# A change to a kernel

A Trainium2 kernel in raw Bass. Each change is traced through the code before it is run; then its result is given, and at the end why.

## The inputs

From the reference program:

~~~python
kernel_name = 'mk_recurrent_d2_jaxref_r8_1ae5a8'
~~~

The reference program's inputs, by name, type and shape:

~~~text
L0_attn_x: float32 [4, 1024, 256]
L0_attn_wq: float32 [256, 256]
L0_attn_wk: float32 [256, 256]
L0_attn_wv: float32 [256, 256]
L0_attn_wo: float32 [256, 256]
L0_ffn_w1: float32 [704, 256]
L0_ffn_w2: float32 [704, 256]
L0_ffn_w3: float32 [256, 704]
L1_attn_W_attn: float32 [256, 768]
L1_attn_b_attn: float32 [768]
L1_attn_W_proj: float32 [256, 256]
L1_attn_b_proj: float32 [256]
L1_ffn_w_gate: float32 [256, 1024]
L1_ffn_w_up: float32 [256, 1024]
L1_ffn_w_down: float32 [1024, 256]
~~~

## The kernel

This version passes the check below. Parts that the changes do not touch are left out, as marked.

~~~python
from contextlib import ExitStack
import concourse.bass as bass
from concourse import mybir
F32 = mybir.dt.float32
F32R = mybir.dt.float32r
BF16 = mybir.dt.bfloat16
ALU = mybir.AluOpType
ACT = mybir.ActivationFunctionType
AX = mybir.AxisListType
P = 128
BANK = 512
B, T, D = 4, 1024, 256
HEADS, DH = 16, 16
KI = D // P
TILES = T // P
HG = 4
GROUPS = HEADS // HG
HC = P // DH
VW = 32
HID = (704, 1024)
EPS_LN = 1e-5
NEG = -1e30
LOWEST = -3e38
SPLITS = 96
# ... lines 25 to 30 left out
S_QB, S_KB, S_VB, S_PB = 0, KI, 2 * KI, 2 * KI + D
S_END = 2 * KI + 2 * D
BASE = 512
# ... lines 34 to 56 left out
def ternary_weights(nc, name, raw_dram, width, out, pieces, floor, eps, count, gammas):
    with ExitStack() as ctx:
# ... lines 59 to 69 left out
        half = ctx.enter_context(nc.sbuf_tensor(f"{name}_half", [P, 2, n], F32))
# ... lines 71 to 107 left out
def layer_norm_dve(nc, dve, k, sems, bufs):
    x_loaded, bn_done, stats_done, rstd_done, xn_done, stood_alone, xn_free = sems
    x_in, xn, bn, mv, var_eps, rstd = bufs
    dve.wait_ge(x_loaded, BASE + (k + 1) * 16)
    for i in range(4):
        nc.vector.bn_stats(bn[:, i], x_in[:, i]).then_inc(bn_done, 1)
    for i in range(4):
        if i == 0:
            dve.wait_ge(bn_done, BASE + k * 4 + 4)
            dve.sem_inc(stood_alone, 1)
        nc.vector.bn_aggr(mv[:, i], bn[:, i]).then_inc(stats_done, 1)
    dve.wait_ge(stats_done, BASE + k * 5 + 4)
    nc.vector.tensor_scalar(var_eps[:], mv[:, :, 1], EPS_LN, None, ALU.add).then_inc(stats_done, 1)
    dve.wait_ge(rstd_done, BASE + k + 1)
    dve.wait_ge(xn_free[0], BASE + xn_free[1])
    for i in range(4):
        ins = nc.vector.tensor_scalar(xn[:, i], x_in[:, i], mv[:, i, 0:1], rstd[:, i:i + 1],
                                      ALU.subtract, ALU.mult)
    ins.then_inc(xn_done, 1)
def ffn_pass(nc, known, layer, x_dram, g_dram, w_up_parts, w_down_parts, gammas, consts):
    sparse = layer == 1
    NCH = 4 if sparse else 3
    BLOCKS = B * T // BANK
    BT = BANK // P
# ... lines 132 to 134 left out
    with ExitStack() as ctx:
# ... lines 136 to 138 left out
        def sem(nm):
            counts.append(semaphore(nc, known, f"ffn_{nm}"))
            return counts[-1]
        x_in = sb("x_in", [P, BT, D], F32)
        xn = sb("xn", [P, BT, D], F32)
        bn = sb("bn", [P, BT, 6], F32)
        mv = sb("mv", [P, BT, 2], F32)
        var_eps = sb("var_eps", [P, BT], F32)
        rstd = sb("rstd", [P, BT], F32)
# ... lines 148 to 160 left out
        ps_xT = ctx.enter_context(nc.psum_tensor(f"f{layer}_ps_xT", [P, KI, BANK], F32))
        ps_down = ctx.enter_context(nc.psum_tensor(f"f{layer}_ps_down", [P, 2, BANK], F32))
        x_loaded, bn_done, stats_done, rstd_done, xn_done = (
            sem("x_loaded"), sem("bn_done"), sem("stats_done"), sem("rstd_done"), sem("xn_done"))
        half_set, stood_alone = sem("half_set"), sem("stood_alone")
        turned, xT_high, xT_ready = sem("turned"), sem("xT_high"), sem("xT_ready")
# ... lines 167 to 176 left out
        def rows(v, k):
            return v[bass.ds(k, 1)].rearrange("o p i d -> p (o i) d")
# ... lines 179 to 200 left out
            def inverse_deviation(k):
                pool.wait_ge(stats_done, BASE + k * 5 + 5)
                nc.gpsimd.tensor_tensor(rstd[:], var_eps[:], minus_half[:], ALU.pow).then_inc(rstd_done, 1)
# ... lines 204 to 282 left out
        ln_sems = (x_loaded, bn_done, stats_done, rstd_done, xn_done, stood_alone)
        ln_bufs = (x_in, xn, bn, mv, var_eps, rstd)
        @block.vector
        def _(dve):
            def norm(k):
                layer_norm_dve(nc, dve, k, ln_sems + ((xT_ready, k * KI),), ln_bufs)
            def low_xT(k):
                for ki in range(KI):
                    dve.wait_ge(xT_high, BASE + k * KI + ki + 1)
                    nc.vector.tensor_tensor(xT[1][:, ki], ps_xT[:, ki], xT[0][:, ki].bitcast(F32),
                                            ALU.subtract).then_inc(xT_ready, 1)
# ... lines 294 to 353 left out
        def _(pe):
            def turn(k):
                for ki in range(KI):
                    if ki == 0:
                        pe.wait_ge(xn_done, BASE + k + 1)
                    pe.wait_ge(xT_ready, BASE + (k - 1) * KI + ki + 1)
                    for i in range(BT):
                        ins = nc.tensor.transpose(ps_xT[:, ki, i * P:(i + 1) * P], xn[:, i, ki * P:(ki + 1) * P], ident)
                    ins.then_inc(turned, 1)
            def up(k, half):
                for m in range(NCH):
# ... lines 365 to 368 left out
                    for which, taken, full in ((0, gate_taken, gate_full), (1, hid_done, up_full)):
                        pe.wait_ge(taken, BASE + n - 1)
                        out = ps_up[0:w, 2 * n_par(half, m) + which]
                        for ki in range(KI):
                            for c, (wp, xp) in enumerate(passes):
                                ins = nc.tensor.matmul(out, w_up_parts[wp][:, which, ki, half * NCH + m, 0:w],
# ... lines 375 to 377 left out
            def down(k, half):
# ... lines 379 to 382 left out
                for i in range(BT):
                    for m in range(NCH):
                        w = MEMB[half * NCH + m]
                        for c, (wp, hp) in enumerate(passes):
                            ins = nc.tensor.matmul(
# ... lines 388 to 392 left out
                ins.then_inc(down_done, 1)
            turn(0)
            up(0, 0)
            up(0, 1)
            with pe.Fori(1, BLOCKS) as k:
                turn(k)
                down(k - 1, 0)
                up(k, 0)
                down(k - 1, 1)
                up(k, 1)
            down(BLOCKS - 1, 0)
# ... lines 404 to 411 stand in the diff
PROJECT = [[("q", c, 0), ("q", c, 1), ("k", c, 0), ("k", c, 1), ("v", c, 0), ("v", c, 1)] for c in range(KI)]
NORM = [("x", u, ki) for u in range(2) for ki in range(KI)]
OUTS = [("o", 2), ("o", 3)]
TURN_SLOT, BACK_SLOT, HIGH_SLOT = 22, 26, 29
BEHIND = 16
# ... lines 417 to 423 stand in the diff
            at[g][40] = ("m", (g + 1) % GROUPS)
# ... lines 425 to 444 stand in the diff
    HT = TILES // 2
    RP = 12
    BLKS = BANK // VW
    NE, NM = 3, 3
    with ExitStack() as ctx:
        def sb(nm, shape, dt):
            return ctx.enter_context(nc.sbuf_tensor(f"a{layer}_{nm}", shape, dt))
        def ps(nm, n):
            return ctx.enter_context(nc.psum_tensor(f"a{layer}_{nm}", [P, n, BANK], F32))
        counts = []
        def sem(nm):
            counts.append(semaphore(nc, known, f"att_{nm}"))
            return counts[-1]
        x_in = sb("x_in", [P, HT, D], F32)
        bn = sb("bn", [P, HT, 6], F32)
        mv = sb("mv", [P, HT, 2], F32)
        var_eps = sb("var_eps", [P, HT], F32)
        rstd = sb("rstd", [P, HT], F32)
        minus_half = sb("minus_half", [P, HT], F32)
        xT = [sb(f"xT{i}", [P, KI, T], F32R) for i in range(2)]
        qk = sb("qk", [P, 2, BANK], F32)
        rest = sb("rest", [P, 2, BANK], F32)
        parts = sb("parts", [P, 2, 3, T], BF16)
        q_stack = sb("q_stack", [P, HEADS, T], BF16)
        k_stack = sb("k_stack", [P, HEADS, T], BF16)
        v = sb("v", [P, TILES, HEADS, VW], F32)
        max_in = sb("max_in", [P, 2, 2, HG, TILES], F32)
# ... lines 472 to 483 left out
        x_old = sb("x_old", [P, 4, D], F32)
# ... lines 485 to 490 left out
        x_loaded, bn_done, stats_done, rstd_done, xn_done = (
            sem("x_loaded"), sem("bn_done"), sem("stats_done"), sem("rstd_done"), sem("xn_done"))
        const_set, dve_set, stood_alone = sem("const_set"), sem("dve_set"), sem("stood_alone")
        small_full = sem("small_full")
        xT_high, xT_ready = sem("xT_high"), sem("xT_ready")
        qk_ready, high_done, rest_done, mid_done, low_done = (
            sem("qk_ready"), sem("high_done"), sem("rest_done"), sem("mid_done"), sem("low_done"))
        parts_stored, stack_loaded, v_ready = sem("parts_stored"), sem("stack_loaded"), sem("v_ready")
        max_full, max_taken = sem("max_full"), sem("max_taken")
        neg_step = sem("neg_step")
        max_step, max_split, maxT_ready, maxT_loaded = sem("max_step"), sem("max_split"), sem("maxT_ready"), sem("maxT_loaded")
        masked = sem("masked")
        exp_full, exp_done, pv_done = sem("exp_full"), sem("exp_done"), sem("pv_done")
        pv_turned, inverted, pair_done, turned_back = sem("pv_turned"), sem("inverted"), sem("pair_done"), sem("turned_back")
        attn_high, attn_ready = sem("attn_high"), sem("attn_ready")
        ends_loaded = [sem("ends_loaded_even"), sem("ends_loaded_odd")]
        s_done, gated, x_added, out_stored = (
            sem("s_done"), sem("gated"), sem("x_added"), sem("out_stored"))
        block = ctx.enter_context(nc.Block())
        ident = consts[:, C_IDENT:C_IDENT + P]
        x_half = x_dram.rearrange("(k i p) d -> k p i d", i=HT, p=P)
        x_pair = x_dram.rearrange("(k i p) d -> k p i d", i=2, p=P)
        g_pair = g_dram.rearrange("(k i p) d -> k p i d", i=2, p=P)
        out_pair = out_dram.rearrange("(k i p) d -> k p i d", i=2, p=P)
        def rows(view, k):
            return view[bass.ds(k, 1)].rearrange("o p i d -> p (o i) d")
        def pair_of(buf, i):
# ... lines 518 to 530 stand in the diff
            return group_no(b, g) * len(STEPS) + s
        def lead_tile(g, n):
            groups, tile = (1, n + LEAD) if n + LEAD < SLOTS else (2, n + LEAD - SLOTS)
            return (g + groups) // GROUPS, (g + groups) % GROUPS, tile
        def width(t, j):
            start = max(j * P, t * BANK)
            return start, (t + 1) * BANK - start
        @block.sync
        def _(sp):
            for s in counts:
                sp.sem_inc(s, BASE)
            def load_x(b, u):
                sp.wait_ge(xT_ready, BASE + (b * 2 + u) * KI)
                sp.dma_start(x_in[:], rows(x_half, b * 2 + u)).then_inc(x_loaded, 16)
            def stack(b, c):
                sp.wait_ge(low_done, BASE + (b * KI + c) * 4 + 4)
                sp.wait_ge(stack_loaded, BASE + (b * KI + c - 1) * 192)
                sp.dma_start(stack_dram[c].rearrange("q w p t -> p q w t"), parts[:]).then_inc(parts_stored, 16)
                sp.wait_ge(parts_stored, BASE + (b * KI + c + 1) * 16)
                sp.wait_ge(pv_done, BASE + step_no(b - 1, 2 * c + 1, len(STEPS) - 1) + 1)
                for s in range(SPLITS // DH):
                    for dst, w, which in ((q_stack, 0, Q_PARTS[s]), (k_stack, 1, K_PARTS[s])):
                        sp.dma_start(dst[s * DH:(s + 1) * DH, c * HC:(c + 1) * HC, :],
                                     stack_dram[c, w, which].rearrange("(h d) t -> d h t", d=DH)).then_inc(stack_loaded, 16)
            def load_max(b, g):
                if g == 0:
                    sp.wait_ge(const_set, BASE + CONSTS_SET)
                sp.wait_ge(maxT_ready, BASE + group_no(b, g) + 1)
                for h in range(HG):
                    sp.dma_start(q_stack[MAX_AT:P, g * HG + h, :],
                                 maxT[h * MAXROWS:(h + 1) * MAXROWS, :]).then_inc(maxT_loaded, 16)
            def load_ends(b, i):
                sp.wait_ge(out_stored, BASE + (b * 4 + i - 1) * 16)
                sp.dma_start(pair_of(x_old, i), rows(x_pair, b * 4 + i)).then_inc(ends_loaded[i % 2], 16)
                sp.dma_start(pair_of(g_in, i), rows(g_pair, b * 4 + i)).then_inc(ends_loaded[i % 2], 16)
# ... lines 566 to 606 stand in the diff
            def rest_of(b, c, n):
                no = (b * KI + c) * 4 + n
                w, cols = n // 2, slice((n % 2) * BANK, (n % 2 + 1) * BANK)
                pool.wait_ge(high_done, BASE + no + 1)
                pool.wait_ge(low_done, BASE + no - 1)
                nc.gpsimd.tensor_tensor(rest[:, n % 2], qk[:, n % 2], parts[:, w, 0, cols],
                                        ALU.subtract).then_inc(rest_done, 1)
            def low_part(b, c, n):
                no = (b * KI + c) * 4 + n
                w, cols = n // 2, slice((n % 2) * BANK, (n % 2 + 1) * BANK)
                pool.wait_ge(mid_done, BASE + no + 1)
                nc.gpsimd.tensor_tensor(parts[:, w, 2, cols], rest[:, n % 2], parts[:, w, 1, cols],
                                        ALU.subtract).then_inc(low_done, 1)
            zero = pool.to_reg(0.0)
            def mask(b, g, s):
                at = s * HG % RP
                pool.wait_ge(exp_done, BASE + step_no(b, g, s) * HG + HG)
# ... lines 624 to 641 left out
            def normalise(b, g, t):
                no = group_no(b, g) * 2 + t
                pool.wait_ge(inverted, BASE + no + 1)
                pool.wait_ge(turned_back, BASE + (b * KI + g // 2) * 2 + t - 1)
                nc.gpsimd.tensor_tensor(pair[:, t, :, g % 2], turned[:, :, 0:DH],
                                        inverse[:].unsqueeze(2).broadcast_to([P, BLKS, DH]),
                                        ALU.mult).then_inc(pair_done, 1)
            def low_attention(b, c, t):
                no = (b * KI + c) * 2 + t
                pool.wait_ge(attn_high, BASE + no + 1)
                cols = slice(t * BANK, (t + 1) * BANK)
                nc.gpsimd.tensor_tensor(attn[1][:, c, cols], attn_raw[:], attn[0][:, c, cols].bitcast(F32),
                                        ALU.subtract).then_inc(attn_ready, 1)
            def add(b, i):
                no = b * 4 + i
                pool.wait_ge(ends_loaded[i % 2], BASE + (b * 2 + i // 2 + 1) * 32)
                pool.wait_ge(s_done, BASE + no + 1)
                gate, new = flat(pair_of(g_in, i)), flat(pair_of(x_old, i))
# ... lines 660 to 703 stand in the diff
                act.wait_ge(small_full, BASE + small_count(sec, it, ("x", u, ki)))
                nc.scalar.activation(xT[0][:, ki, u * BANK:(u + 1) * BANK], ps_small[:, 0],
                                     ACT.Copy).then_inc(xT_high, 1)
            def take_qk(sec, it, b, what, c, u):
                n = (2 if what == "k" else 0) + u
                no = (b * KI + c) * 4 + n
                act.wait_ge(small_full, BASE + small_count(sec, it, (what, c, u)))
                act.wait_ge(rest_done, BASE + no - 1)
                scale, bias = 1.0, 0.0
                if what == "q":
                    scale = s_qscale if layer == 0 else DH ** -0.5
                if biased:
                    at = (S_QB if what == "q" else S_KB) + c
                    bias = small[:, at:at + 1]
                nc.scalar.activation(qk[:, n % 2], ps_small[:, 0], ACT.Identity, scale=scale, bias=bias).then_inc(qk_ready, 1)
# ... lines 719 to 723 left out
            def middle_part(b, c, n):
                no = (b * KI + c) * 4 + n
# ... lines 726 to 728 left out
            def take_v(sec, it, b, c, u):
# ... lines 730 to 732 left out
                dst = v[:, u * HT:(u + 1) * HT, c * HC:(c + 1) * HC, 0:DH]
                src = ps_small[:, 0].rearrange("p (i h d) -> p i h d", i=HT, d=DH)
                nc.scalar.activation(dst, src, ACT.Copy).then_inc(v_ready, 1)
            def take_max(sec, it, b, g):
                act.wait_ge(small_full, BASE + small_count(sec, it, ("m", g)))
                act.wait_ge(maxT_loaded, BASE + group_no(b, g) * 64)
                src = ps_small[0:HG * MAXROWS, 0].bitcast(BF16)
                nc.scalar.activation(maxT[:], src, ACT.Copy).then_inc(maxT_ready, 1)
            def high_attention(b, c, t):
                act.wait_ge(turned_back, BASE + (b * KI + c) * 2 + t + 1)
                act.wait_ge(s_done, BASE + b * 4)
                nc.scalar.activation(attn[0][:, c, t * BANK:(t + 1) * BANK], attn_raw[:], ACT.Copy).then_inc(attn_high, 1)
            def exponential(b, g, n):
                s, h = n // HG, n % HG
                no = step_no(b, g, s) * HG + h
                _, w = width(*STEPS[s])
# ... lines 749 to 769 stand in the diff
                    take_xT(sec, it, b, key[1], key[2])
                elif kind in "qk":
                    take_qk(sec, it, b, kind, key[1], key[2])
                elif kind == "v" and not biased:
# ... lines 774 to 797 stand in the diff
                cols = slice(u * BANK, (u + 1) * BANK)
                nc.vector.tensor_tensor(xT[1][:, ki, cols], ps_small[:, 0], xT[0][:, ki, cols].bitcast(F32),
                                        ALU.subtract).then_inc(xT_ready, 1)
            def take_v(sec, it, b, c, u):
                dve.wait_ge(small_full, BASE + small_count(sec, it, ("v", c, u)))
                dve.wait_ge(pv_done, BASE + step_no(b - 1, 2 * c + 1, len(STEPS) - 1) + 1)
                dst = v[:, u * HT:(u + 1) * HT, c * HC:(c + 1) * HC, 0:DH]
                src = ps_small[:, 0].rearrange("p (i h d) -> p i h d", i=HT, d=DH)
                for i in range(HT):
                    bias = small[:, S_VB + c * P:S_VB + (c + 1) * P].rearrange("p (h d) -> p h d", d=DH)
                    ins = nc.vector.tensor_tensor(dst[:, i], src[:, i], bias, ALU.add)
                ins.then_inc(v_ready, 1)
            def maximum(b, g, tile):
                no = group_no(b, g) * SLOTS + tile
# ... lines 812 to 832 left out
            def turn(b, g, t):
                no = group_no(b, g) * 2 + t
                dve.wait_ge(pv_done, BASE + step_no(b, g, 3 if t == 0 else 11) + 1)
                dve.wait_ge(pair_done, BASE + no)
                nc.vector.transpose(turned[:].rearrange("p k c -> p (k c)"), ps_pv[:, 0]).then_inc(pv_turned, 1)
                dve.wait_ge(pv_turned, BASE + no + 1)
                nc.vector.reciprocal(inverse[:], turned[:, :, DH]).then_inc(inverted, 1)
            def turn_back(b, c, t):
                dve.wait_ge(pair_done, BASE + group_no(b, 2 * c + 1) * 2 + t + 1)
                dve.wait_ge(attn_ready, BASE + (b * KI + c) * 2 + t)
                nc.vector.transpose(attn_raw[:], pair[:, t].rearrange("p k e d -> p (k e d)")).then_inc(turned_back, 1)
            def scale_out(sec, it, b, i):
                no = b * 4 + i
                dve.wait_ge(small_full, BASE + small_count(sec, it, ("o", i)))
                dve.wait_ge(gated, BASE + no - 1)
                out = s_scaled[:, i % 2]
                if biased:
                    bias = small[:, S_PB:S_PB + D]
                    for j in range(2):
                        ins = nc.vector.tensor_tensor(out[:, j * D:(j + 1) * D], ps_small[:, 0, j * D:(j + 1) * D],
                                                      bias, ALU.add)
                    ins.then_inc(s_done, 1)
                else:
                    nc.vector.tensor_scalar(out, ps_small[:, 0], gammas[:, 5:6], None, ALU.mult).then_inc(s_done, 1)
            def small_item(sec, it, key, b):
                kind = key[0]
                if kind == "x":
                    low_xT(sec, it, b, key[1], key[2])
                elif kind == "v" and biased:
# ... lines 862 to 907 stand in the diff
            def taken(item, b):
                kind = item[0]
                if kind == "x":
                    return xT_ready, (b * 2 + item[1]) * KI + item[2] + 1
                if kind in "qk":
                    return high_done, (b * KI + item[1]) * 4 + (2 if kind == "k" else 0) + item[2] + 1
                if kind == "v":
                    return v_ready, (b * KI + item[1]) * 2 + item[2] + 1
                if kind == "m":
                    return maxT_ready, group_no(b, item[1]) + 1
                return s_done, b * 4 + item[1] + 1
            def project(b, what, c, u):
                pe.wait_ge(xT_ready, BASE + (b + 1) * 2 * KI)
                for ki in range(KI):
                    for n, (wp, xp) in enumerate(passes):
                        ins = nc.tensor.matmul(out, w_parts[wp][:, "qk".index(what), ki, c * P:(c + 1) * P],
# ... lines 924 to 926 left out
            def values(c, u):
                for i in range(HT):
                    tile = slice((u * HT + i) * P, (u * HT + i + 1) * P)
                    for ki in range(KI):
                        for n, (wp, xp) in enumerate(passes):
                            ins = nc.tensor.matmul(out[:, i * P:(i + 1) * P], xT[xp][:, ki, tile],
# ... lines 933 to 936 left out
            def turn_x(b, u, ki):
                pe.wait_ge(xn_done, BASE + b * 2 + u + 1)
                for i in range(HT):
                    ins = nc.tensor.transpose(out[:, i * P:(i + 1) * P], x_in[:, i, ki * P:(ki + 1) * P], ident)
                ins.then_inc(small_full, 1)
            def turn_max(b, g):
                pe.wait_ge(max_split, BASE + group_no(b, g) + 1)
                to = out[0:HG * MAXROWS].bitcast(BF16)
                for i in range(TILES):
                    ins = nc.tensor.transpose(to[:, i * P:(i + 1) * P],
# ... lines 947 to 958 left out
            def small_item(item, b, before):
                for it, bb in before:
                    s, count = taken(it, bb)
                    pe.wait_ge(s, BASE + count)
                kind = item[0]
                if kind == "x":
                    turn_x(b, item[1], item[2])
                elif kind in "qk":
                    project(b, kind, item[1], item[2])
                elif kind == "v":
                    values(item[1], item[2])
                elif kind == "m":
                    turn_max(b, item[1])
                else:
                    project_out(b, item[1])
            def max_tile(b, g, tile):
                no = group_no(b, g) * SLOTS + tile
# ... lines 976 to 984 left out
            def scores(b, g, n):
# ... lines 986 to 989 left out
                no = step_no(b, g, s) * HG + h
# ... lines 991 to 993 left out
                nc.tensor.matmul(ps_exp[:, n % NE, 0:w], k_stack[:, head, j * P:(j + 1) * P],
                                 q_stack[:, head, q0:q0 + w], start=True, stop=True).then_inc(exp_full, 1)
            def weigh(b, g, s):
                t, j = STEPS[s]
                q0, w = width(t, j)
                first, last = s in (0, 4), s in (3, len(STEPS) - 1)
                if s in DIAGONAL:
                    pe.wait_ge(masked, BASE + group_no(b, g) * len(DIAGONAL) + DIAGONAL.index(s) + 1)
                else:
                    pe.wait_ge(exp_done, BASE + step_no(b, g, s) * HG + HG)
                if first:
                    pe.wait_ge(pv_turned, BASE + group_no(b, g) * 2 + t)
                    if t == 0:
                        pe.wait_ge(v_ready, BASE + (b * KI + g // 2 + 1) * 2)
                for h in range(HG):
                    ins = nc.tensor.matmul(ps_pv[h * VW:(h + 1) * VW, 0, q0 - t * BANK:q0 - t * BANK + w],
# ... lines 1010 to 1051 stand in the diff
    x1_dram = nc.dram_tensor("x_after_layer_0", [B * T, D], F32).ap()
    stack_dram = nc.dram_tensor("qk_parts", [KI, 2, 3, P, T], BF16).ap()
    with ExitStack() as ctx:
        consts = ctx.enter_context(nc.sbuf_tensor("consts", [P, C_END], F32))
        small = ctx.enter_context(nc.sbuf_tensor("small", [P, S_END], F32))
        gammas = ctx.enter_context(nc.sbuf_tensor("gammas", [P, 8], F32))
        with ExitStack() as c0:
            loaded = nc.alloc_semaphore("consts_loaded")
# ... lines 1060 to 1062 left out
            def _(sp):
                sp.dma_start(consts[:], consts_dram).then_inc(loaded, 16)
                sp.dma_start(small[:], small_dram).then_inc(loaded, 16)
            @block.vector
            def _(dve):
# ... lines 1068 to 1149 left out
    def rows(a):
        return np.ascontiguousarray(a.reshape(P, -1))
# ... lines 1152 to 1173 left out
~~~

## The check

Each version is built for the chip and then run in the instruction-level simulator with its race detector on. The run must end, and the outputs must be finite and agree with the reference within bounds. A version can fail by a data race, a semaphore race, a deadlock, NaN or inf, wrong values, a read of memory that it has not written, or a refusal by the build. The simulator fills memory that was never written with NaN and refuses most reads of bytes that still belong to an earlier tile.

## Change 1, to the kernel above

~~~diff
--- before.py
+++ after.py
@@ -404,8 +404,13 @@
             down(BLOCKS - 1, 1)
 SLOTS = 48
 LEAD = 12
-NORM_SLOTS = (1, 13)
-CONSTS_SET = 5
+LN_WORK = {(0, 33): ("aggregate", 0, 0), (1, 24): ("aggregate", 1, 0)}
+for _i in range(4):
+    LN_WORK[0, 20 + 3 * _i] = ("statistics", 0, _i)
+    LN_WORK[0, 38 + 2 * _i] = ("norm", 0, _i)
+    LN_WORK[1, 12 + 3 * _i] = ("statistics", 1, _i)
+    LN_WORK[1, 28 + 2 * _i] = ("norm", 1, _i)
+CONSTS_SET = 4
 STEPS = [(0, j) for j in (0, 3, 1, 2)] + [(1, j) for j in (0, 7, 1, 6, 2, 5, 3, 4)]
 DIAGONAL = [s for s, (t, j) in enumerate(STEPS) if j * P >= t * BANK]
 PIECES = [(0, 0), (4, 0), (1, 0), (5, 0), (2, 0), (6, 0), (4, 1), (7, 0), (5, 1), (3, 0), (6, 1), (7, 1)]
@@ -417,7 +422,8 @@
 WEIGH_LAG = 6
 SPLIT_MAX_SLOT = 36
 PART_SLOTS = ((4, 7, 10, 13), (5, 8, 13, 15))
-def small_work(last):
+def small_work(kind):
+    last = kind == "last"
     at = [dict() for _ in range(GROUPS)]
     for g in range(GROUPS):
         if g < GROUPS - 1 or not last:
@@ -425,20 +431,23 @@
     for n, item in enumerate(PROJECT[1]):
         at[0][1 + 3 * n] = item
     at[GROUPS - 1].update({36: ("o", 0), 45: ("o", 1)})
+    if kind != "first":
+        at[0].update({20: ("o", 2), 26: ("o", 3)})
     if not last:
         for n, item in enumerate(NORM):
-            at[1][(8, 11, 30, 34)[n]] = item
+            at[1][(2, 5, 37, 43)[n]] = item
         for n, item in enumerate(PROJECT[0]):
             at[2][(1, 4, 9, 11, 14, 17)[n]] = item
     return at
 def is_ahead(item):
     return item[0] == "x" or (item[0] in "qkv" and item[1] == 0) or item == ("m", 0)
-def order_of(last):
-    at = small_work(last)
-    seq = [at[g][n] for g in range(GROUPS) for n in sorted(at[g])]
-    return seq + OUTS
-FIRST = NORM + PROJECT[0] + [("m", 0)]
-PER = len(order_of(False))
+def owner(item, b):
+    return b + 1 if is_ahead(item) else b - 1 if item in OUTS else b
+def order_of(kind):
+    at = small_work(kind)
+    return [at[g][n] for g in range(GROUPS) for n in sorted(at[g])]
+BEFORE = NORM + PROJECT[0] + [("m", 0)]
+PER = len(order_of("body"))
 def attention_pass(nc, known, layer, x_dram, g_dram, out_dram, stack_dram, w_parts, w_out_parts, gammas, consts, small, s_qscale):
     biased = layer == 1
     passes = [(0, 0), (0, 1)] + ([(1, 0)] if len(w_parts) == 2 else [])
@@ -518,13 +527,19 @@
             return buf[:, 2 * (i % 2):2 * (i % 2) + 2]
         def flat(ap):
             return ap.rearrange("p i d -> p (i d)")
-        first_at = {key: n for n, key in enumerate(FIRST)}
-        body_at = {key: n for n, key in enumerate(order_of(False))}
-        last_at = {key: n for n, key in enumerate(order_of(True))}
-        def small_count(section, it, key):
-            if section == "first":
-                return first_at[key] + 1
-            return len(FIRST) + it * PER + (last_at if section == "last" else body_at)[key] + 1
+        order = {"before": BEFORE, "first": order_of("first"), "body": order_of("body"),
+                 "last": order_of("last"), "behind": OUTS}
+        def small_count(kind, it, key):
+            n = order[kind].index(key) + 1
+            if kind == "before":
+                return n
+            n = n + len(BEFORE)
+            if kind == "first":
+                return n
+            n = n + len(order["first"])
+            if kind == "behind":
+                return n + (B - 2) * PER + len(order["last"])
+            return n + (it - 1) * PER
         def group_no(b, g):
             return b * GROUPS + g
         def step_no(b, g, s):
@@ -566,41 +581,44 @@
             def store_ends(b, i):
                 sp.wait_ge(x_added, BASE + b * 4 + i + 1)
                 sp.dma_start(rows(out_pair, b * 4 + i), pair_of(x_old, i)).then_inc(out_stored, 16)
-            def sequence(b, more):
+            def sequence(b, kind):
+                more = kind != "last"
+                if more:
+                    load_x(b + 1, 0)
                 stack(b, 1)
+                if kind != "first":
+                    store_ends(b - 1, 2)
+                    store_ends(b - 1, 3)
                 load_ends(b, 0)
                 load_ends(b, 1)
                 load_max(b, 1)
                 if more:
-                    load_x(b + 1, 0)
                     load_x(b + 1, 1)
                 load_max(b, 2)
                 if more:
                     stack(b + 1, 0)
                 load_max(b, 3)
+                store_ends(b, 0)
                 if more:
                     load_max(b + 1, 0)
-                for i in range(4):
-                    store_ends(b, i)
-                    if i < 2:
-                        load_ends(b, i + 2)
+                store_ends(b, 1)
+                load_ends(b, 2)
+                load_ends(b, 3)
             load_x(0, 0)
             load_x(0, 1)
             stack(0, 0)
             load_max(0, 0)
-            with sp.Fori(0, B - 1) as b:
-                sequence(b, True)
-            sequence(B - 1, False)
+            sequence(0, "first")
+            with sp.Fori(1, B - 1) as b:
+                sequence(b, "body")
+            sequence(B - 1, "last")
+            store_ends(B - 1, 2)
+            store_ends(B - 1, 3)
             sp.wait_ge(out_stored, BASE + B * 64)
         @block.gpsimd
         def _(pool):
             nc.gpsimd.memset(minus_half[:], -0.5).then_inc(const_set, 1)
-            nc.gpsimd.memset(max_in[:], LOWEST).then_inc(const_set, 1)
-            nc.gpsimd.memset(v[:], 1.0).then_inc(const_set, 1)
-            pool.wait_ge(const_set, BASE + CONSTS_SET - 2)
-            nc.gpsimd.memset(q_stack[SPLITS:P], 0.0).then_inc(const_set, 1)
-            nc.gpsimd.memset(k_stack[SPLITS:P], 1.0).then_inc(const_set, 1)
-            pool.wait_ge(const_set, BASE + CONSTS_SET)
+            pool.wait_ge(const_set, BASE + 1)
             def inverse_deviation(b, u):
                 pool.wait_ge(stats_done, BASE + (b * 2 + u) * 5 + 5)
                 nc.gpsimd.tensor_tensor(rstd[:], var_eps[:], minus_half[:], ALU.pow).then_inc(rstd_done, 1)
@@ -660,44 +678,53 @@
                 nc.gpsimd.tensor_tensor(gate, s_scaled[:, i % 2], gate, ALU.mult).then_inc(gated, 1)
                 pool.wait_ge(gated, BASE + no + 1)
                 nc.gpsimd.tensor_tensor(new, gate, new, ALU.add).then_inc(x_added, 1)
-            def sequence(b, last):
-                at = small_work(last)
+            def sequence(b, kind):
+                at, last = small_work(kind), kind == "last"
                 for g in range(GROUPS):
+                    bg, gg = (b, g - 1) if g else (b - 1, GROUPS - 1)
                     for n in range(SLOTS):
-                        if not last and g == 1 and n in NORM_SLOTS:
-                            inverse_deviation(b + 1, NORM_SLOTS.index(n))
+                        item = at[g].get(n, ("",))
+                        if not last and LN_WORK.get((g, n), ("",))[0] == "aggregate":
+                            inverse_deviation(b + 1, LN_WORK[g, n][1])
                         if n == TURN_SLOT:
                             normalise(b, g, 0)
-                        if n == TURN_SLOT - BEHIND and g:
-                            normalise(b, g - 1, 1)
-                        if n in at[g] and at[g][n][0] in "qk":
-                            kind, c, u = at[g][n]
-                            rest_of(b + 1 - c, c, (2 if kind == "k" else 0) + u)
+                        if n == TURN_SLOT - BEHIND and (g or kind != "first"):
+                            normalise(bg, gg, 1)
+                        if item[0] in ("q", "k"):
+                            what, c, u = item
+                            rest_of(b + 1 - c, c, (2 if what == "k" else 0) + u)
                         if g in (0, 2) and n in PART_SLOTS[g // 2] and not (g == 2 and last):
                             low_part(b + g // 2, 1 - g // 2, PART_SLOTS[g // 2].index(n))
                         if n == HIGH_SLOT and g % 2:
                             low_attention(b, g // 2, 0)
-                        if n == HIGH_SLOT - BEHIND and g == 2:
-                            low_attention(b, 0, 1)
+                        if n == HIGH_SLOT - BEHIND and (g == 2 or (g == 0 and kind != "first")):
+                            low_attention(bg, gg // 2, 1)
                         if n == SPLIT_MAX_SLOT and not (last and g == GROUPS - 1):
                             split_max(b + (g + 1) // GROUPS, (g + 1) % GROUPS)
-                        if n in at[g] and at[g][n][0] == "o":
-                            add(b, at[g][n][1])
+                        if item[0] == "o":
+                            add(owner(item, b), item[1])
                         if n % HG == HG - 1 and n // HG in DIAGONAL:
                             mask(b, g, n // HG)
-                normalise(b, GROUPS - 1, 1)
-                low_attention(b, 1, 1)
-                for _, i in OUTS:
-                    add(b, i)
             inverse_deviation(0, 0)
+            nc.gpsimd.memset(v[:], 1.0).then_inc(const_set, 1)
             inverse_deviation(0, 1)
+            pool.wait_ge(const_set, BASE + 2)
+            pool.wait_ge(rstd_done, BASE + 2)
+            nc.gpsimd.memset(q_stack[SPLITS:P], 0.0).then_inc(const_set, 1)
+            nc.gpsimd.memset(k_stack[SPLITS:P], 1.0).then_inc(const_set, 1)
+            pool.wait_ge(const_set, BASE + CONSTS_SET)
             for n in range(4):
                 rest_of(0, 0, n)
                 low_part(0, 0, n)
             split_max(0, 0)
-            with pool.Fori(0, B - 1) as b:
-                sequence(b, False)
-            sequence(B - 1, True)
+            sequence(0, "first")
+            with pool.Fori(1, B - 1) as b:
+                sequence(b, "body")
+            sequence(B - 1, "last")
+            normalise(B - 1, GROUPS - 1, 1)
+            low_attention(B - 1, 1, 1)
+            for _, i in OUTS:
+                add(B - 1, i)
         @block.scalar
         def _(act):
             def take_xT(sec, it, b, u, ki):
@@ -749,21 +776,22 @@
                 act.wait_ge(exp_full, BASE + no + 1)
                 act.wait_ge(pv_done, BASE + step_no(b, g, s) + 1 - RP // HG)
                 nc.scalar.activation(probs[:, n % RP, 0:w], ps_exp[:, n % NE, 0:w], ACT.Exp).then_inc(exp_done, 1)
-            def sequence(sec, b, last):
-                more = not last
-                at = small_work(last)
+            def sequence(b, kind):
+                at, last = small_work(kind), kind == "last"
                 for g in range(GROUPS):
                     for n in range(SLOTS):
                         if n in at[g]:
-                            small_item(sec, b, at[g][n], b + 1 if is_ahead(at[g][n]) else b)
+                            small_item(kind, b, at[g][n], owner(at[g][n], b))
                         if g in (0, 2) and n in PART_SLOTS[g // 2] and not (g == 2 and last):
                             middle_part(b + g // 2, 1 - g // 2, PART_SLOTS[g // 2].index(n))
                         exponential(b, g, n)
                         if n == HIGH_SLOT and g % 2:
                             high_attention(b, g // 2, 0)
-                        if n == HIGH_SLOT - BEHIND and g == 2:
-                            high_attention(b, 0, 1)
-                high_attention(b, 1, 1)
+                        if n == HIGH_SLOT - BEHIND:
+                            if g == 2:
+                                high_attention(b, 0, 1)
+                            elif g == 0 and kind != "first":
+                                high_attention(b - 1, 1, 1)
             def small_item(sec, it, key, b):
                 kind = key[0]
                 if kind == "x":
@@ -774,24 +802,41 @@
                     take_v(sec, it, b, key[1], key[2])
                 elif kind == "m":
                     take_max(sec, it, b, key[1])
-            for key in FIRST:
-                small_item("first", 0, key, 0)
+            for key in BEFORE:
+                small_item("before", 0, key, 0)
                 if key[0] in "qk":
                     middle_part(0, 0, (2 if key[0] == "k" else 0) + key[2])
-            with act.Fori(0, B - 1) as b:
-                sequence("body", b, False)
-            sequence("last", B - 1, True)
+            sequence(0, "first")
+            with act.Fori(1, B - 1) as b:
+                sequence(b, "body")
+            sequence(B - 1, "last")
+            high_attention(B - 1, 1, 1)
         @block.vector
         def _(dve):
             nc.vector.memset(mask_add[:, 0:BANK - P], 0.0).then_inc(dve_set, 1)
             nc.vector.tensor_copy(mask_add[:, BANK - P:BANK], consts[:, C_MAXMASK:C_MAXMASK + P]).then_inc(dve_set, 1)
             nc.vector.tensor_copy(ident_b[:], ident).then_inc(dve_set, 1)
-            dve.wait_ge(const_set, BASE + CONSTS_SET)
-            ln_sems = (x_loaded, bn_done, stats_done, rstd_done, xn_done, stood_alone)
-            ln_bufs = (x_in, x_in, bn, mv, var_eps, rstd)
-            def norm(b, u):
-                free = (xT_ready, (b * 2 + u) * KI)
-                layer_norm_dve(nc, dve, b * 2 + u, ln_sems + (free,), ln_bufs)
+            nc.vector.memset(max_in[:], LOWEST).then_inc(dve_set, 1)
+            dve.wait_ge(dve_set, BASE + 4)
+            def statistics(b, u, i):
+                if i == 0:
+                    dve.wait_ge(x_loaded, BASE + (b * 2 + u + 1) * 16)
+                nc.vector.bn_stats(bn[:, i], x_in[:, i]).then_inc(bn_done, 1)
+            def aggregate(b, u):
+                no = b * 2 + u
+                dve.wait_ge(bn_done, BASE + no * 4 + 4)
+                dve.sem_inc(stood_alone, 1)
+                for i in range(HT):
+                    nc.vector.bn_aggr(mv[:, i], bn[:, i]).then_inc(stats_done, 1)
+                dve.wait_ge(stats_done, BASE + no * 5 + 4)
+                nc.vector.tensor_scalar(var_eps[:], mv[:, :, 1], EPS_LN, None, ALU.add).then_inc(stats_done, 1)
+            def norm(b, u, i):
+                if i == 0:
+                    dve.wait_ge(rstd_done, BASE + b * 2 + u + 1)
+                ins = nc.vector.tensor_scalar(x_in[:, i], x_in[:, i], mv[:, i, 0:1], rstd[:, i:i + 1],
+                                              ALU.subtract, ALU.mult)
+                if i == HT - 1:
+                    ins.then_inc(xn_done, 1)
             def low_xT(sec, it, b, u, ki):
                 no = (b * 2 + u) * KI + ki
                 dve.wait_ge(xT_high, BASE + no + 1)
@@ -862,46 +907,58 @@
                     take_v(sec, it, b, key[1], key[2])
                 elif kind == "o":
                     scale_out(sec, it, b, key[1])
-            def sequence(sec, b, last):
-                at = small_work(last)
+            def sequence(b, kind):
+                at, last = small_work(kind), kind == "last"
                 for g in range(GROUPS):
+                    bg, gg = (b, g - 1) if g else (b - 1, GROUPS - 1)
                     for n in range(SLOTS):
-                        if not last and g == 1 and n in NORM_SLOTS:
-                            norm(b + 1, NORM_SLOTS.index(n))
                         if n in at[g]:
-                            small_item(sec, b, at[g][n], b + 1 if is_ahead(at[g][n]) else b)
+                            small_item(kind, b, at[g][n], owner(at[g][n], b))
+                        if not last and (g, n) in LN_WORK:
+                            what, u, i = LN_WORK[g, n]
+                            if what == "statistics":
+                                statistics(b + 1, u, i)
+                            elif what == "aggregate":
+                                aggregate(b + 1, u)
+                            else:
+                                norm(b + 1, u, i)
                         if n == TURN_SLOT:
                             turn(b, g, 0)
                         if n == BACK_SLOT and g % 2:
                             turn_back(b, g // 2, 0)
-                        if n == TURN_SLOT - BEHIND and g:
-                            turn(b, g - 1, 1)
-                        if n == BACK_SLOT - BEHIND and g == 2:
-                            turn_back(b, 0, 1)
+                        if n == TURN_SLOT - BEHIND and (g or kind != "first"):
+                            turn(bg, gg, 1)
+                        if n == BACK_SLOT - BEHIND and (g == 2 or (g == 0 and kind != "first")):
+                            turn_back(bg, gg // 2, 1)
                         ahead, mg, tile = lead_tile(g, n)
                         if last and ahead:
                             continue
                         maximum(b + ahead, mg, tile)
                         if tile == SLOTS - 1:
                             negate_max(b + ahead, mg)
-                turn(b, GROUPS - 1, 1)
-                turn_back(b, 1, 1)
-                for _, i in OUTS:
-                    scale_out(sec, b, b, i)
             for u in range(2):
-                norm(0, u)
+                for i in range(HT):
+                    statistics(0, u, i)
+                aggregate(0, u)
+                for i in range(HT):
+                    norm(0, u, i)
                 for ki in range(KI):
-                    low_xT("first", 0, 0, u, ki)
+                    low_xT("before", 0, 0, u, ki)
             for key in PROJECT[0]:
-                small_item("first", 0, key, 0)
+                small_item("before", 0, key, 0)
             for tile in range(SLOTS):
                 maximum(0, 0, tile)
             negate_max(0, 0)
             for tile in range(LEAD):
                 maximum(0, 1, tile)
-            with dve.Fori(0, B - 1) as b:
-                sequence("body", b, False)
-            sequence("last", B - 1, True)
+            sequence(0, "first")
+            with dve.Fori(1, B - 1) as b:
+                sequence(b, "body")
+            sequence(B - 1, "last")
+            turn(B - 1, GROUPS - 1, 1)
+            turn_back(B - 1, 1, 1)
+            for _, i in OUTS:
+                scale_out("behind", B - 1, B - 1, i)
         @block.tensor
         def _(pe):
             out = ps_small[:, 0]
@@ -1010,42 +1067,48 @@
                                            v[:, j, g * HG + h], probs[:, (s * HG + h) % RP, 0:w],
                                            start=first, stop=last)
                 ins.then_inc(pv_done, 1)
-            def sequence(b, last):
-                at = small_work(last)
-                before = [(("o", 3), b - 1), (("m", 0), b)]
+            def sequence(b, kind):
+                at, last = small_work(kind), kind == "last"
+                before = [(("m", 0), b)]
                 for g in range(GROUPS):
                     for n in range(SLOTS):
                         if n in at[g]:
                             item = at[g][n]
-                            bb = b + 1 if is_ahead(item) else b
-                            small_item(item, bb, before)
-                            before = [(item, bb)]
+                            small_item(item, owner(item, b), before)
+                            before = [(item, owner(item, b))]
                         scores(b, g, n)
                         behind = n - WEIGH_LAG - (HG - 1)
-                        if behind % HG == 0 and (behind >= 0 or g):
-                            weigh(b, g if behind >= 0 else g - 1, behind // HG % len(STEPS))
+                        if behind % HG == 0:
+                            if behind >= 0:
+                                weigh(b, g, behind // HG)
+                            elif g:
+                                weigh(b, g - 1, len(STEPS) + behind // HG)
+                            elif kind != "first":
+                                weigh(b - 1, GROUPS - 1, len(STEPS) + behind // HG)
                         ahead, mg, tile = lead_tile(g, n)
                         if not (last and ahead):
                             max_tile(b + ahead, mg, tile)
-                for n in range(WEIGH_LAG // HG, -1, -1):
-                    weigh(b, GROUPS - 1, len(STEPS) - 1 - n)
-                for item in OUTS:
-                    small_item(item, b, before)
-                    before = [(item, b)]
-            pe.wait_ge(dve_set, BASE + 3)
-            pe.wait_ge(const_set, BASE + CONSTS_SET)
+            pe.wait_ge(dve_set, BASE + 4)
             before = []
-            for item in FIRST[:-1]:
+            for item in BEFORE[:-1]:
                 small_item(item, 0, before)
                 before = [(item, 0)]
+            pe.wait_ge(const_set, BASE + CONSTS_SET)
             for tile in range(SLOTS):
                 max_tile(0, 0, tile)
-            small_item(FIRST[-1], 0, before)
+            small_item(BEFORE[-1], 0, before)
             for tile in range(LEAD):
                 max_tile(0, 1, tile)
-            with pe.Fori(0, B - 1) as b:
-                sequence(b, False)
-            sequence(B - 1, True)
+            sequence(0, "first")
+            with pe.Fori(1, B - 1) as b:
+                sequence(b, "body")
+            sequence(B - 1, "last")
+            for n in range(WEIGH_LAG // HG, -1, -1):
+                weigh(B - 1, GROUPS - 1, len(STEPS) - 1 - n)
+            before = [(("o", 1), B - 1)]
+            for item in OUTS:
+                small_item(item, B - 1, before)
+                before = [(item, B - 1)]
 def build(nc, x, consts_dram, small_dram, a0_w, a0_wo, f0_up, f0_down, a1_w, a1_wo, f1_up, f1_down, out):
     known = {}
     g_dram = nc.dram_tensor("gate", [B * T, D], F32).ap()
~~~

### Trace

1. Hunks in order.
- Constants: `LN_WORK` replaces `NORM_SLOTS`; `CONSTS_SET` 5 to 4.
- `small_work`, `owner`, `order_of`, `BEFORE`: ("o",2) and ("o",3) move to the next batch's group 0, slots 20 and 26; "x" moves to group 1, slots 2, 5, 37, 43.
- `small_count`: five sections for `small_full`.
- SP: `load_x`, `store_ends`, `load_ends` reordered; batch 0 peeled.
- Pool: the `max_in` memset leaves, the `v` memset moves between the two `inverse_deviation` calls, and the stack memsets follow; tails move into the next batch.
- ACT: `high_attention(b - 1, 1, 1)` moves to slot 13.
- DVE: `max_in` memset, split norm (`bn`, `mv`, `var_eps`, `rstd`, `x_in`), late `turn`/`turn_back`.
- PE: late `weigh`, a new `before`, and a later `const_set` wait.

2. `small_count`. "before" gives n. "first" adds len(BEFORE). "body" with it=1 adds len(first)+0, and with it=2 adds PER. "last" with it=3 adds 2*PER. "behind" adds (B-2)*PER = 2*PER plus len(last). The loop `Fori(1, B - 1)` runs b=1,2, which is two PERs. PE issues items in the sorted slot order that `order_of` lists. Counts agree.

3. `const_set`. Pool increments for `minus_half` (1), `v` (2), `q_stack` and `k_stack` (3, 4). The waits shown are 1, 2, 4, and 4 on PE and in `load_max`. The count is complete. `dve_set` reaches 4 with `max_in`, and DVE and PE both wait for 4. DVE writes `max_in` itself before any `maximum`.

4. Could a `take_v` write into `v` meet the Pool memset of 1.0, since PE now projects before waiting on `const_set`? `project` and so the later `values` follow `pe.wait_ge(xT_ready, BASE + (b + 1) * 2 * KI)` = 4. That needs `xn_done` 2, which needs `rstd_done` 2, from the Pool instruction after the memset. Each Q7 core runs its shares in order and an instruction completes only when all eight are done (the Trainium skill, GPSIMD Engine Reference), so the memset has completed. Both writers of `v` wait on `small_full` behind this. Closed.

5. Prologue progress. Of `dve_set` and `const_set`, PE waits only for `dve_set` 4 before it turns x. `load_x(0,1)` waits for `xT_ready` 2, which DVE's `low_xT` for u=0 gives. Pool then serves `inverse_deviation(0,1)`, fills the stacks, and PE passes `const_set` 4. No cycle. `k_stack[SPLITS:P]` is written before the first `max_tile` and score.

6. Split norm. Statistics at (0,20..29), aggregate (0,33), norm (0,38..44); second half at (1,12..21), (1,24), (1,28..34). `aggregate` waits `bn_done` no*4+4 and `stats_done` no*5+4, so both statistics and mean are complete before use. Is `var_eps` rewritten while Pool reads it? Before aggregate u=1, norm u=0 waited `rstd_done`; likewise before the next batch. Is `rstd` rewritten while norm u=0 reads it? Pool waits for count 5 of the next `stats_done`, incremented by a later DVE instruction on a strict FIFO. Closed.

7. `x_in` lost its `xn_free` wait. `load_x` itself waits `xT_ready` (b*2+u)*KI, after all transposes of the old contents, and statistics waits `x_loaded`. Norm in place follows the `bn_done` wait. The second load waits on x items at (1,2),(1,5); DVE reads it first at (1,12). PE's x item at 37 needs norm ending at DVE 34. Progress holds. `xT` is overwritten in group 1, after batch b's c=1 projections in group 0.

8. Late `weigh`. behind = n-9: n=1 gives -8, step 10; n=5 gives -4, step 11; n=9 starts step 0. Step 0 waits `pv_turned` for all earlier groups, given by `turn(b-1,3,1)` at DVE slot 6, which needs only PE slot 5. `exponential` at n=4 needs `pv_done` 48b-1, met by PE slot 1. `probs` indices continue since 48 is a multiple of 12.

9. Late chain at group 0: turn 6, normalise 6, turn_back 10, high 13, low 13, o2 at 20, o3 at 26. For g=0, (bg, gg//2) = (b-1, 1); for g=2 it is (b, 0). `high_attention(b,0,0)` at (1,29) waits `s_done` b*4, which o3 of b-1 meets. `stack(b,1)` waits `pv_done` of (b-1,3,11), met at PE slot 5; group 2's tiles first need it at slot 36.

10. PE `before = [(("m", 0), b)]` at the start of every sequence. In group 3 the order is o0 at 36, m0 at 40, o1 at 45. So for b=1 the first item ("q",1,0), at slot 1, writes `ps_small` without waiting for `s_done` of o1. Does anything else order `scale_out(b-1,1)` before it? DVE runs `small_item` at slot 45 before `maximum` at slot 45. `ps("...", n)` banks with `NM = 3` hold one tile each; at slot 0 of the next sequence (tile 12) PE reuses the bank of slot 45's tile, and must have waited for that `maximum`. The item at slot 1 follows it on PE. DVE completes in order, so the read of `ps_small` is over. The exact wait is in left-out lines 976 to 984, but reuse of three banks requires it. It closes with no slot to spare. The final tail uses `("o", 1)` directly.

11. `out_stored`. SP issues `store_ends(b-1,2)` and `store_ends(b-1,3)`, then `load_ends(b,0)` waits (4b-1)*16. Two stores can be in flight on one semaphore, and the Trainium skill (DMA: Bandwidth & Descriptors) says early completions of the second may fill that count. Likewise `store_ends(b,0)`, `store_ends(b,1)`, then `load_ends(b,2)`. The same two-in-flight form already stood before: stores 2 and 3, then the next `load_ends(b,0)` waiting for three, with no intervening store wait. That resemblance does not prove it safe: the old wait came much later. Here the first store of each pair is issued about six or nine slots before the second, so it should have landed. This stays a possible, not certain, semaphore race.

12. SP order and totals. `add(b-1,2)` at slot 20 needs `load_ends(b-1,2)`, issued at the end of the former sequence. `add(b,0)` at (3,36) needs a load issued after slot 26 of group 0. `ends_loaded` per parity is reused only after the earlier add was stored. The final wait is B*64 = 256 = 16 stores of 16. No cycle.

13. Weighing. No certain fault was found. The riskiest new access is the first group 0 projection into `ps_small` after o1, closed by the three-bank reuse wait behind `maximum` at slot 45. The remaining doubts are the `out_stored` count and the unseen `max_tile` wait. The forecast is a pass.

Verdict before the run: it passes the check (chance of passing: 75 in 100).

### Result

The version failed with a semaphore race.

~~~text
SemaphoreRace: SP (I-1201) waits for semaphore $192 att_out_stored >= 528, which can be met by SP (I-1191) (incremented it to 528) and also by SP (I-1199) (incremented it to 544): on hardware the wait may pass after either.
~~~

## Trying a fix

Step 11: 528 is 512+16, the wait of `load_ends(0, 2)`. I-1191 is `store_ends(0, 0)`; I-1199, `store_ends(0, 1)`, is already in flight. Here each load is put before the next store. The pair before `load_ends(b, 0)` has the same slip and gets the same order.

~~~diff
--- before.py
+++ after.py
@@ -589,6 +589,7 @@
                 if kind != "first":
                     store_ends(b - 1, 2)
+                load_ends(b, 0)
+                if kind != "first":
                     store_ends(b - 1, 3)
-                load_ends(b, 0)
                 load_ends(b, 1)
                 load_max(b, 1)
@@ -600,8 +601,8 @@
                 load_max(b, 3)
                 store_ends(b, 0)
+                load_ends(b, 2)
                 if more:
                     load_max(b + 1, 0)
                 store_ends(b, 1)
-                load_ends(b, 2)
                 load_ends(b, 3)
             load_x(0, 0)
~~~

The four loads now wait for 4b-1, 4b, 4b+1 and 4b+2 stores, exactly the stores issued by then, so no uncounted increment is in flight; the last wait still counts all 16. SP waits for a store before `load_max(b + 1, 0)`, but that store needs nothing later from SP, so no cycle arises. What remains is a fault that the first one hid, above all the `ps_small` reuse that rests on left-out lines of `max_tile`. Chance of passing: 77 in 100.

The patched version passed the check.

The run confirms that the two reordered pairs pass the check; the patched version was not run on a chip. The patch cures the fault. It gives up overlap: SP waits for `store_ends(b, 0)` to land before `load_max(b + 1, 0)`, and for `store_ends(b - 1, 2)` before the next store. "exactly the stores issued by then" fails at `load_ends(0, 0)`: it waits for 496 with none issued, harmlessly. No run tested the `load_ends(b, 0)` hunk alone.

## Why change 1 failed

The deciding rule stands in the message and in the Trainium skill, "DMA: Bandwidth & Descriptors": two DMAs in flight must not share a semaphore when the wait asks for less than both. Before the change `load_ends(b, i + 2)` stood directly after `store_ends(b, i)`, so its wait counted every store issued by then.

By that page the count does not protect a chip either: the second store's engine completions can fill it while the first still reads `x_old`. Within one ring the load's later write comes after the store's earlier read, but nothing is ordered across engines, so safety would rest on both DMAs putting the same bytes on the same engines.

The trace in hindsight. Step 11 found the very lines and then discounted them: "so it should have landed". The add slots 36 and 45 give a time gap, not an order; SP waits for `x_added`, never for the first store before it issues the second. The arithmetic is the same on every schedule, so "possible, not certain" was false for the checker.

The step also compared an older form and rightly said that the resemblance proves nothing; that form covers stores 2 and 3 alone. There the old `sequence` ran `stack(b, 1)` of the next batch first, with its full wait on `parts_stored`; a strongly ordered increment on all 16 engines lands after their earlier writes. That likely protected `load_ends(b, 0)`. The change put both stores behind `stack(b, 1)`. Step 13 then ranked this below the `ps_small` access, which no run reported, and forecast a pass. In the patched version `load_ends(b, 0)` and `load_ends(b, 2)` each precede the second store of their pair.

To carry over. When DMA starts are reordered, recount for each wait on their shared semaphore how many increments are already issued. If more are issued than the wait asks for, and no earlier wait already shows the counted ones landed, the extra ones must be ordered after the counted ones; expected timing gives no such order.
